# A change to a kernel

A Trainium2 kernel in raw Bass. Each change is traced through the code before it is run; then its result is given, and at the end why.

## The inputs

From the reference program:

~~~python
kernel_name = 'mk_adaln_attn_ffn_d2_seqx_r4_0f3c48'
~~~

The reference program's inputs, by name, type and shape:

~~~text
x: float32 [4, 512, 512]
fside_BxSxS_0: float32 [4, 512, 512]
cond_512: float32 [4, 128]
L0_cond_w: float32 [512]
L0_cond_u: float32 [512]
L0_attn_Wq: float32 [512, 512]
L0_attn_Wk: float32 [512, 512]
L0_attn_Wv: float32 [512, 512]
L0_attn_Wo: float32 [512, 512]
L0_attn_bo: float32 [512]
L0_cond2_w: float32 [512]
L0_cond2_u: float32 [512]
L0_ffn_rg_w: float32 [16, 512]
L0_ffn_ru_w: float32 [16, 512]
L0_ffn_extra_scale: float32 [16]
L0_ffn_extra_bias: float32 [16]
L0_ffn_Wg: float32 [16, 352, 512]
L0_ffn_Wu: float32 [16, 352, 512]
L0_ffn_Wd: float32 [16, 512, 352]
L0_ffn_Sg: float32 [704, 512]
L0_ffn_Su: float32 [704, 512]
L0_ffn_Sd: float32 [512, 704]
L1_cond_w: float32 [512]
L1_cond_u: float32 [512]
L1_attn_conv_w: float32 [512, 1, 4]
L1_attn_conv_b: float32 [512]
L1_attn_xproj_w: float32 [160, 512]
L1_attn_dtproj_w: float32 [512, 128]
L1_attn_dtproj_b: float32 [512]
L1_attn_A_log: float32 [512, 16]
L1_attn_D_skip: float32 [512]
L1_cond2_w: float32 [512]
L1_cond2_u: float32 [512]
L1_ffn_conv_w: float32 [512, 2]
L1_ffn_Wq: float32 [512, 256]
L1_ffn_Wk: float32 [512, 256]
L1_ffn_Wv: float32 [512, 512]
L1_ffn_Wg: float32 [512, 512]
L1_ffn_router_w: float32 [16, 32, 2]
L1_ffn_Wout: float32 [512, 512]
~~~

## The kernel

This version passes the check below. Parts that the changes do not touch are left out, as marked.

~~~python
from contextlib import ExitStack
import concourse.bass as bass
from concourse import mybir
F32 = mybir.dt.float32
I32 = mybir.dt.int32
U32 = mybir.dt.uint32
BF16 = mybir.dt.bfloat16
ALU = mybir.AluOpType
ACT = mybir.ActivationFunctionType
AX = mybir.AxisListType
ZERO = 1
P = 128
NB = 4
T = 512
C = 512
NC = C // P
NT = T // P
# ... lines 18 to 27 left out
TOPK = 4
I = 352
ISH = 704
NTOK = NB * T
TT = NTOK // P
NBLK = NTOK * TOPK // P + E
# ... lines 34 to 41 left out
        self.eng, self.sem, self.base, self.n = eng, sem, 0, 0
# ... lines 43 to 55 left out
def build(nc, io):
    ctx = ExitStack()
    with ctx:
        fresh = []
        def sem(name, stack=None):
            fresh.append((stack or ctx).enter_context(nc.semaphore(name)))
            return fresh[-1]
# ... lines 63 to 82 left out
        X = sb("X", [P, NK * T])
        ident = sb("ident", [P, P])
        par = sb("par", [P, NLAYER * NK, 4])
        tfs = sb("tfs", [P, NB])
        posk = sb("posk", [P, TT, TOPK], U32)
        wkk = sb("wkk", [P, TT, TOPK])
        banks = ctx.enter_context(nc.psum_tensor("bank", [P, 8, T], F32))
        psum = [banks[:, i, :] for i in range(8)]
        Xe = nc.dram_tensor("Xe_scratch", [NBLK * P, C], F32, kind="Internal").ap()
        Ye = nc.dram_tensor("Ye_scratch", [NBLK * P, C], F32, kind="Internal").ap()
        G_dram = nc.dram_tensor("G_scratch", [NLAYER * NK, P, T], F32, kind="Internal").ap()
# ... lines 94 to 183 left out
        with ExitStack() as st:
# ... lines 185 to 196 left out
            with nc.Block() as block:
# ... lines 198 to 217 left out
                def _(pool):
                    pool.memset(ones[:], 1.0).then_inc(c_pool, 1)
                    pool.memset(ident[:], 0.0).then_inc(c_pool, 1)
                    pool.wait_ge(c_pool, ZERO + 2)
                    pool.affine_select(out=ident[:], in_=ident[:], compare_op=ALU.not_equal, fill=1.0, base=0,
# ... lines 223 to 277 left out
        attention(nc, io, {**locals(), "sem": stage_sem, "pair": lambda n: [stage_sem(n + "0"), stage_sem(n + "1")]})
# ... lines 279 to 282 left out
def attention(nc, io, g):
    sb, sem, pair, X, ident, psum, G_dram = (g[k] for k in ("sb", "sem", "pair", "X", "ident", "psum", "G_dram"))
# ... lines 285 to 320 left out
    with ExitStack() as st:
# ... lines 322 to 363 left out
        with nc.Block() as block:
# ... lines 365 to 408 left out
            def _(pe):
# ... lines 410 to 453 left out
                def transposes(x, part):
                    qt = x % NT
                    for i, heads in list(enumerate(BUNCH[qt]))[2 * part:2 * part + 2]:
# ... lines 457 to 459 left out
                        for a, hh in enumerate(heads):
                            for kb in range(qt + 1):
                                at = (a * (qt + 1) + kb) * P
                                mm = pe.transpose(ps_t[q % 2][:, at:at + P], prob[hh][:, kb * P:kb * P + P], ident[:])
                        mm.then_inc(a_t, 1)
                def turn_sums(grp):
# ... lines 466 to 468 left out
                    for qt in range(NT):
                        mm = pe.transpose(ps_t[q % 2][:, qt * P:qt * P + P], rq[:, qt].rearrange("p h d -> p (h d)"),
                                          ident[:])
# ... lines 472 to 492 left out
                def head():
# ... lines 494 to 499 left out
                    for tt in range(NT):
                        product("v", 0, tt, ps_s[tt][:]).then_inc(a_h, 1)
# ... lines 502 to 520 left out
            def _(act):
# ... lines 522 to 524 left out
                def evict(x):
# ... lines 526 to 532 left out
                    elif kind == "k":
# ... lines 534 to 549 left out
                def sigmoid(b):
                    if b >= 2:
                        act.wait_ge(a_pr, ZERO + use_no["k", b - 2, NHG - 1] + 1)
                    act.activation(r[b % 2][:].rearrange("p c t -> p (c t)"), X[:, b * NC * T:(b + 1) * NC * T],
                                   ACT.Sigmoid).then_inc(a_sig, 1)
# ... lines 555 to 573 left out
                sigmoid(0)
# ... lines 575 to 578 left out
                for tt in range(NT):
                    evict_head(2 + tt, v[0][:, tt, :], ps_s[tt][:])
                wkv(EDGE)
                begun = EDGE + 1
                for x in range(STEPS):
# ... lines 584 to 594 left out
                    if x % ROW == 6 and x // ROW + 1 < NB:
                        sigmoid(x // ROW + 1)
# ... lines 597 to 599 left out
            def _(dve):
                own = Steps(dve, wk_own)
                own.n = FIRST * g["WKV_OWN"]
                def gated(b):
                    dve.wait_ge(a_g, ZERO + b * 16 + 16)
                    dve.wait_ge(a_sig, ZERO + b + 1)
                    rc = r[b % 2][:].rearrange("p c t -> p (c t)")
                    dve.scalar_tensor_tensor(rc, rc, tfs[:, b:b + 1], gt[:], ALU.mult, ALU.mult).then_inc(a_r, 1)
# ... lines 608 to 642 left out
                def add(b, m, bank):
                    xk = X[:, (b * NC + m) * T:(b * NC + m + 1) * T]
                    return dve.scalar_tensor_tensor(xk, bank, bo[:, m:m + 1], xk, ALU.add, ALU.add)
                gated(0)
                dve.wait_ge(a_mask, ZERO + 3)
                dve.tensor_copy(mask16[:], mask[:]).then_inc(a_m16, 1)
                dve.tensor_copy(ident16[:], ident[:]).then_inc(a_m16, 1)
# ... lines 650 to 659 left out
                for x in range(STEPS):
# ... lines 661 to 671 left out
                    if x % ROW == 8 and x // ROW + 1 < NB:
                        gated(x // ROW + 1)
# ... lines 674 to 681 left out
def experts(nc, io, g):
    sb, sem, pair, X, ident, psum, G_dram = (g[k] for k in ("sb", "sem", "pair", "X", "ident", "psum", "G_dram"))
    Xe, Ye, posk, wkk = (g[k] for k in ("Xe", "Ye", "posk", "wkk"))
    SJ = [(0, 128), (128, 128), (256, 128), (384, 128), (512, 96), (608, 96)]
    NSJ = len(SJ)
    with ExitStack() as keep:
# ... lines 688 to 713 left out
        with ExitStack() as st:
# ... lines 715 to 726 left out
            before = sb("before", [P, P], stack=st)
# ... lines 728 to 742 left out
            ps_g, ps_u, ps_y = psum[4:6], psum[6:8], psum[0:2]
            with nc.Block() as block:
# ... lines 745 to 763 left out
                def _(pool):
# ... lines 765 to 791 left out
                    for t in range(TT):
                        for k in range(TOPK):
# ... lines 794 to 797 left out
                    pool.wait_ge(m_sc, 16 * TT * TOPK)
                @block.tensor
                def _(pe):
                    def shared(b, base):
# ... lines 802 to 811 left out
                        for c in range(NC):
                            p = c % 2
                            pe.wait_ge(s_yf[p], ZERO + b * 2 + c // 2)
                            for j, (at, n) in enumerate(SJ):
                                mm = pe.matmul(ps_y[p][:], sd[0:n, j, c * P:c * P + P], hsh[0:n, j, :],
# ... lines 817 to 824 left out
                    for t in range(TT):
                        b, tt, p = t // NT, t % NT, t % 2
                        cols = slice(tt * P, tt * P + P)
# ... lines 828 to 832 left out
                        for c in range(NC):
                            mm = pe.transpose(ps_t[p][:, c * P:c * P + P], R[:, b * NC + c, cols], ident[:])
# ... lines 835 to 876 left out
                def _(dve):
# ... lines 878 to 891 left out
                    def add_shared(b):
                        for c in range(NC):
# ... lines 894 to 896 left out
                            dve.tensor_tensor(xk, xk, ps_y[p][:], ALU.add).then_inc(s_yf[p], 1)
# ... lines 898 to 922 left out
                    dve.tensor_scalar(flat["M"], flat["rank"], TOPK - 0.5, None, ALU.is_lt).then_inc(m_M, 1)
# ... lines 924 to 941 left out
                    for k in range(TOPK):
# ... lines 943 to 947 left out
                        own(dve.tensor_reduce(wkk[:, :, k], S["t1"], AX.X, ALU.add)); own.sync()
# ... lines 949 to 971 left out
        with ExitStack() as st:
# ... lines 973 to 982 left out
            ps_x, ps_g, ps_u, ps_h, ps_y = psum[0:2], psum[2:4], psum[4:6], psum[6], psum[7]
# ... lines 984 to 986 left out
            with nc.Block() as block:
# ... lines 988 to 1048 left out
                def _(pe):
                    def turn_x(m, q, i):
# ... lines 1051 to 1053 left out
                        for c in range(NC):
                            mm = pe.transpose(ps_x[p][:, c * P:c * P + P], xg[q][:, c * P:c * P + P], ident[:])
# ... lines 1056 to 1068 left out
                    def turn_h(n, m, p):
                        pe.wait_ge(b_h[p], ZERO + m + 1)
                        pe.wait_ge(b_hte, ZERO + n)
                        for j, (at, w) in enumerate(IJ):
                            mm = pe.transpose(ps_h[0:w, j * P:j * P + P], h[p][:, at:at + w], ident[:])
                        mm.then_inc(b_ht, 1)
                    def down(n, m, p, par):
                        pe.wait_ge(b_hte, ZERO + n + 1)
                        pe.wait_ge(b_ye, ZERO + n)
                        for j, (at, w) in enumerate(IJ):
                            mm = pe.matmul(ps_y[:], hT[p][0:w, j, :], wd[0:w, bass.ds(par * DW + j * C, C)],
# ... lines 1080 to 1104 left out
                    turn_h(NBLK - 1, NBLK // 2 - 1, 1)
                    down(NBLK - 1, NBLK // 2 - 1, 1, slot_of(NBLK - 1))
                @block.scalar
                def _(act):
                    def evict_x(n, m, p):
                        act.wait_ge(b_tx[p], ZERO + m + 1)
                        act.activation(xgT[p][:].rearrange("p c t -> p (c t)"), ps_x[p][:], ACT.Copy
                                       ).then_inc(b_xt[p], 1)
                    def evict_y(n, m, p):
                        act.wait_ge(b_y, ZERO + n + 1)
                        act.wait_ge(b_st[p], ZERO + m * 16)
                        act.activation(ys[p][:], ps_y[:], ACT.Copy).then_inc(b_ye, 1)
                    def body(i, tiles, first=False, last=False):
                        for q in range(UN):
                            n, m, p = i * UN + q, i * 2 + q // 2, q % 2
                            act.wait_ge(b_gate[p], ZERO + m + 1)
                            act.activation(sl[p][:], ps_g[p][:, 0:I], ACT.Silu).then_inc(b_sl[p], 1)
                            if q < UN - 1 or not last:
                                evict_x(n + 1, m + p, 1 - p)
                            if tiles and q % 2 == 0:
                                g["wkv_scalar"](act, wkv_at(i, q // 2)[0], q // 2)
                            if q or not first:
                                evict_y(n - 1, m - 1 + p, 1 - p)
                    evict_x(0, 0, 0)
                    body(0, True, first=True)
                    with act.Fori(1, WITH) as i:
                        body(i, True)
                    with act.Fori(WITH, NBLK // UN - 1) as i:
                        body(i, False)
                    body(NBLK // UN - 1, False, last=True)
                    evict_y(NBLK - 1, NBLK // 2 - 1, 1)
                @block.vector
                def _(dve):
                    own = Steps(dve, g["wk_own"])
                    own.n = g["own_after_router"]
                    def evict_h(n, m, p):
                        dve.wait_ge(b_ht, ZERO + n + 1)
                        own(dve.tensor_copy(hT[p][:, 0:2, :].rearrange("p c t -> p (c t)"), ps_h[:, 0:2 * P]))
                        w = IJ[2][1]
                        own.sync()
                        dve.tensor_copy(hT[p][0:w, 2, :], ps_h[0:w, 2 * P:3 * P]).then_inc(b_hte, 1)
                    def body(i, tiles, first=False):
                        for q in range(UN):
                            n, m, p = i * UN + q, i * 2 + q // 2, q % 2
                            if tiles and not p:
                                tile = g["wkv_vector"](dve, wkv_at(i, q // 2)[0], q // 2, wkv_at(i, q // 2)[1],
                                                       own, euv_here=True)
                            if q or not first:
                                evict_h(n - 1, m - 1 + p, 1 - p)
                            if tiles:
                                for _ in range(3 if p else 2):
                                    next(tile)
                            dve.wait_ge(b_sl[p], ZERO + m + 1)
                            dve.wait_ge(b_gu[p], ZERO + m + 1)
                            dve.tensor_tensor(h[p][:], sl[p][:], ps_u[p][:, 0:I], ALU.mult).then_inc(b_h[p], 1)
                            if tiles:
                                for _ in range(4):
                                    next(tile)
                    body(0, True, first=True)
                    for start, stop, tiles in ((1, WITH, True), (WITH, NBLK // UN - 1, False)):
                        with dve.Fori(start, stop) as i:
                            own.enter(i - start, UN + (2 * (g["WKV_OWN"] + 1) if tiles else 0))
                            body(i, tiles)
                            own.leave(stop - start)
                    body(NBLK // UN - 1, False)
                    evict_h(NBLK - 1, NBLK // 2 - 1, 1)
                    g["own_after_blocks"] = own.n
def state_space(nc, io, g):
    sb, sem, pair, X, ident, psum, G_dram = (g[k] for k in ("sb", "sem", "pair", "X", "ident", "psum", "G_dram"))
    C_dram = nc.dram_tensor("C_scratch", [NS, T], F32, kind="Internal").ap()
    RING = 4
    TAPS = 4
    PAD = TAPS - 1
    ALL = NB * NS
    W_CONV, W_DT, W_DL, W_BC, USES = 0, NC, NC + 1, 2 * NC + 1, 2 * NC + 2
    v_in, v_c, v_sig, v_r, v_u, v_x, v_bc, v_cst, v_du, v_dl, v_a, v_dg = (
        sem(n) for n in ("v_in", "v_c", "v_sig", "v_r", "v_u", "v_x", "v_bc", "v_cst", "v_du", "v_dl", "v_a", "v_dg"))
    v_g = [sem(f"v_g{b}") for b in range(NB)]
    v_w, v_soft, v_ln, v_skip = (sem(n) for n in ("v_w", "v_soft", "v_ln", "v_skip"))
    v_b, v_db = sem("v_b"), sem("v_db")
# ... lines 1185 to 1191 stand in the diff
    g["start"]()
    with ExitStack() as st:
        R = sb("v_R", [P, NK, PAD + T], stack=st)
        sig = sb("v_sigx", [P, NC, T], stack=st)
        u = sb("v_u", [P, NC, T], stack=st)
        du = sb("v_dut", [P, NC, T], stack=st)
        delta = [sb(f"v_delta{j}", [P, NC, T], stack=st) for j in range(2)]
        relu = sb("v_relu", [P, NC, T], stack=st)
        dtT = sb("v_dtT", [P, T], stack=st)
        bcT = sb("v_bcT", [P, T], stack=st)
        ring = [sb(f"v_c{j}", [P, T], stack=st) for j in range(RING)]
        dA, h, hC = ([sb(f"v_{n}{s}", [P, NC, T], stack=st) for s in range(2)] for n in ("dA", "h", "hC"))
        xw = sb("v_xw", [P, NC, DTR + 2 * NS], stack=st)
        dw = sb("v_dw", [P, C], stack=st)
        taps = sb("v_taps", [P, NC, TAPS], stack=st)
        cvec = sb("v_cvec", [P, 3, NC], stack=st)
        diag = sb("v_diag", [P, NC, TAPS, P], stack=st)
        ddiag = sb("v_ddiag", [P, NC, P], stack=st)
        alog = sb("v_alog", [P, NC, NS], stack=st)
        aexp = sb("v_aexp", [P, NC, NS], stack=st)
# ... lines 1212 to 1218 stand in the diff
                sp.dma_start(taps[:], io["taps"]).then_inc(v_in, 16)
                sp.dma_start(cvec[:], io["cvec"]).then_inc(v_in, 16)
                sp.dma_start(xw[:], io["xprojT"].rearrange("(c p) n -> p c n", p=P)).then_inc(v_in, 16)
                sp.dma_start(dw[:], io["dtprojT"]).then_inc(v_in, 16)
                sp.dma_start(alog[:], io["alog"]).then_inc(v_in, 16)
                for b in range(NB):
                    sp.dma_start(R[:, b * NC:b * NC + NC, PAD:],
                                 G_dram[2 * NK + b * NC:2 * NK + b * NC + NC].rearrange("c p t -> p c t")
                                 ).then_inc(v_g[b], 16)
                for b in range(NB):
                    sp.wait_ge(v_bc, ZERO + b + 1)
                    if b:
                        for slot in v_ring:
                            sp.wait_ge(slot, ZERO + b * (NS // RING) * 16)
                    sp.dma_start(C_dram, bcT[NS:2 * NS, :]).then_inc(v_cst, 16)
                    sp.wait_ge(v_cst, ZERO + b * 16 + 16)
                    for n in range(NS):
                        m = b * NS + n
                        if m >= RING:
                            sp.wait_ge(v_hc, ZERO + m + 1 - RING)
                        sp.dma_start(ring[n % RING][:], C_dram[n:n + 1].to_broadcast([P, T])
                                     ).then_inc(v_ring[n % RING], 16)
            @block.gpsimd
            def _(pool):
                pool.memset(R[:, :, 0:PAD], 0.0).then_inc(v_c, 1)
                pool.memset(bcT[:], 0.0).then_inc(v_c, 1)
# ... lines 1245 to 1251 stand in the diff
                            in_offset=bass.IndirectOffsetOnAxis(ap=posk[:, t, k:k + 1], axis=0),
                            bounds_check=NBLK * P - 1, oob_is_err=False).then_inc(d_y[p], 16)
                for m in range(ALL):
                    pool.wait_ge(v_ring[m % RING], ZERO + m // RING * 16 + 16)
                    if m >= 2:
                        pool.wait_ge(v_y, ZERO + m - 1)
                    pool.wait_ge(v_h, ZERO + m + 1)
                    pool.tensor_tensor(hC[m % 2][:], h[m % 2][:],
                                       ring[m % RING][:].rearrange("p (o t) -> p o t", o=1).to_broadcast([P, NC, T]),
                                       ALU.mult).then_inc(v_hc, 1)
            @block.tensor
# ... lines 1263 to 1276 stand in the diff
                        pe.wait_ge(v_u, ZERO + b * NC + c)
                    else:
                        pe.wait_ge(v_r, ZERO + b + 1)
                        if b:
                            pe.wait_ge(v_bc, ZERO + b)
                    for j in range(TAPS):
                        mm = pe.matmul(ps_w[:], diag[:, c, j, :], R[:, b * NC + c, j:j + T],
                                       start=j == 0, stop=j == TAPS - 1)
                    mm.then_inc(v_w, 1)
                def project_dt(b):
                    pe.wait_ge(v_u, ZERO + b * NC + NC)
                    for c in range(NC):
                        mm = pe.matmul(ps_w[:], xw[:, c, 0:DTR], u[:, c, :], start=c == 0, stop=c == NC - 1)
                    mm.then_inc(v_w, 1)
                def delta_of(b, c):
                    if c:
                        pe.wait_ge(v_soft, ZERO + (b * NC + c - 1) * 3 + 2)
                    else:
                        pe.wait_ge(v_x, ZERO + b + 1)
                    pe.matmul(ps_w[:], dw[:, c * P:c * P + P], dtT[:], start=True, stop=True).then_inc(v_w, 1)
                def project_bc(b):
                    pe.wait_ge(v_soft, ZERO + (b * NC + NC - 1) * 3 + 2)
                    for c in range(NC):
                        mm = pe.matmul(ps_w[0:2 * NS, :], xw[:, c, DTR:], u[:, c, :], start=c == 0, stop=c == NC - 1)
                    mm.then_inc(v_w, 1)
                def spread(m):
                    pe.wait_ge(v_bc, ZERO + m // NS + 1)
                    if m:
                        pe.wait_ge(v_db, ZERO + m)
                    n = m % NS
                    pe.matmul(ps_b[:], ident[:, n:n + 1].to_broadcast([P, P]), bcT[:], start=True, stop=True
                              ).then_inc(v_b, 1)
                def row(b):
                    for n in range(NS):
                        m = b * NS + n
                        if m + 2 < ALL:
                            spread(m + 2)
                        if n == 0:
                            if b:
                                pe.wait_ge(v_out, ZERO + b * NC)
                            else:
                                pe.wait_ge(d_x, ZERO + NB * NC)
                        pe.wait_ge(v_hc, ZERO + m + 1)
                        for c in range(NC):
                            mm = pe.matmul(ps_y[c][:], ident[:], hC[m % 2][:, c, :], start=n == 0, stop=n == NS - 1,
                                           skip_group_check=True)
                        mm.then_inc(v_y, 1)
                        if n == 1:
                            for c in range(NC):
                                mm = pe.matmul(ps_y[c][:], ddiag[:, c, :], u[:, c, :], start=False, stop=False,
                                               skip_group_check=True)
                            mm.then_inc(v_skip, 1)
                        if b + 1 < NB:
                            if 2 <= n < 2 + NC:
                                convolve(b + 1, n - 2)
                            elif n == 6:
                                project_dt(b + 1)
                            elif 7 <= n < 7 + NC:
                                delta_of(b + 1, n - 7)
                            elif n == 12:
                                project_bc(b + 1)
                pe.wait_ge(v_in, ZERO + 80)
# ... lines 1339 to 1352 stand in the diff
                    row(b)
            @block.scalar
            def _(act):
                def sigmoid(b):
                    act.wait_ge(d_x, ZERO + b * NC + NC)
                    if b:
                        act.wait_ge(v_r, ZERO + b)
                    act.activation(sig[:].rearrange("p c t -> p (c t)"), X[:, b * NC * T:(b + 1) * NC * T], ACT.Sigmoid
                                   ).then_inc(v_sig, 1)
                def convolved(b, c):
                    act.wait_ge(v_w, ZERO + b * USES + W_CONV + c + 1)
                    if c == 0 and b:
                        act.wait_ge(v_du, ZERO + b)
                        act.wait_ge(v_skip, ZERO + b)
                    act.activation(u[:, c, :], ps_w[:], ACT.Identity, bias=cvec[:, 0, c:c + 1]).then_inc(v_u, 1)
                def low_rank(b):
                    act.wait_ge(v_w, ZERO + b * USES + W_DT + 1)
                    act.activation(dtT[:], ps_w[:], ACT.Copy).then_inc(v_x, 1)
                def softplus(b, c):
                    i = b * NC + c
                    act.wait_ge(v_w, ZERO + b * USES + W_DL + c + 1)
                    if c == 0 and b:
                        act.wait_ge(v_dl, ZERO + b)
                        if b >= 2:
                            act.wait_ge(v_du, ZERO + b - 1)
                            act.wait_ge(v_da, ZERO + (b - 1) * NS)
                    act.activation(delta[b % 2][:, c, :], ps_w[:], ACT.Abs, bias=cvec[:, 1, c:c + 1]).then_inc(v_soft, 1)
                    act.activation(relu[:, c, :], ps_w[:], ACT.Relu, bias=cvec[:, 1, c:c + 1]).then_inc(v_soft, 1)
                    act.wait_ge(v_soft, ZERO + i * 3 + 2)
                    act.activation(delta[b % 2][:, c, :], delta[b % 2][:, c, :], ACT.Exp, scale=-1.0).then_inc(v_soft, 1)
                def logarithm(b):
                    act.wait_ge(v_soft, ZERO + (b + 1) * NC * 3)
                    act.activation(delta[b % 2][:], delta[b % 2][:], ACT.Ln, bias=1.0).then_inc(v_ln, 1)
                def input_output(b):
                    act.wait_ge(v_w, ZERO + b * USES + W_BC + 1)
                    if b:
                        act.wait_ge(v_b, ZERO + b * NS)
                        act.wait_ge(v_cst, ZERO + b * 16)
                    act.activation(bcT[0:2 * NS, :], ps_w[0:2 * NS, :], ACT.Copy).then_inc(v_bc, 1)
                def row(b):
                    act.wait_ge(v_dl, ZERO + b + 1)
                    for n in range(NS):
                        m = b * NS + n
                        if m >= 2:
                            act.wait_ge(v_h, ZERO + m - 1)
                        for c in range(NC):
                            ins = act.activation(dA[m % 2][:, c, :], delta[b % 2][:, c, :], ACT.Exp,
                                                 scale=A[:, c, n:n + 1])
                        ins.then_inc(v_da, 1)
                        if b + 1 < NB:
                            if 4 <= n < 4 + NC:
                                convolved(b + 1, n - 4)
                            elif n == 8:
                                low_rank(b + 1)
                            elif 9 <= n < 9 + NC:
                                softplus(b + 1, n - 9)
                            elif n == 13:
                                logarithm(b + 1)
                            elif n == 15:
                                input_output(b + 1)
                act.wait_ge(v_in, ZERO + 80)
                act.activation(aexp[:], alog[:], ACT.Exp).then_inc(v_a, 1)
# ... lines 1415 to 1432 stand in the diff
            def _(dve):
                own = Steps(dve, v_own)
                def row_of(b, c):
                    return X[:, (b * NC + c) * T:(b * NC + c + 1) * T]
                def add(b):
                    for done in d_done:
                        dve.wait_ge(done, ZERO + b + 1)
                    for c in range(NC):
                        dve.tensor_tensor(row_of(b, c), row_of(b, c), ps_y[c][:], ALU.add).then_inc(d_x, 1)
                def gated(b):
                    x = R[:, b * NC:b * NC + NC, PAD:]
                    dve.wait_ge(v_g[b], ZERO + 16)
                    dve.wait_ge(v_sig, ZERO + b + 1)
                    dve.scalar_tensor_tensor(x, x, g["tfs"][:, b:b + 1], sig[:], ALU.mult, ALU.mult).then_inc(v_r, 1)
                def delta_of(b):
                    dve.wait_ge(v_ln, ZERO + b + 1)
                    dve.tensor_tensor(delta[b % 2][:], relu[:], delta[b % 2][:], ALU.add).then_inc(v_dl, 1)
                def take(b):
                    dve.wait_ge(v_y, ZERO + b * NS + NS)
                    for c in range(NC):
                        dve.tensor_tensor(row_of(b, c), row_of(b, c), ps_y[c][:], ALU.add).then_inc(v_out, 1)
                def scan(m, c):
                    return dve.tensor_tensor_scan(h[m % 2][:, c, :], dA[m % 2][:, c, :], ps_d[c % 2][:], 0.0,
                                                  ALU.mult, ALU.add)
                def inject(m, c):
                    return dve.tensor_tensor(ps_d[c % 2][:], du[:, c, :], ps_b[:], ALU.mult)
                def row(b):
                    dve.wait_ge(v_u, ZERO + b * NC + NC)
                    dve.wait_ge(v_dl, ZERO + b + 1)
                    own.sync()
                    dve.tensor_tensor(du[:], delta[b % 2][:], u[:], ALU.mult).then_inc(v_du, 1)
                    dve.wait_ge(v_du, ZERO + b + 1)
                    for n in range(NS):
                        m = b * NS + n
                        dve.wait_ge(v_b, ZERO + m + 1)
                        if m:
                            dve.wait_ge(v_h, ZERO + m)
                        own(inject(m, 0))
                        own(inject(m, 1))
                        dve.wait_ge(v_da, ZERO + m + 1)
                        if m >= 2:
                            dve.wait_ge(v_hc, ZERO + m - 1)
                        own.sync()
                        own(scan(m, 0))
                        own.sync()
                        own(inject(m, 2))
                        own(scan(m, 1))
                        own.sync()
                        inject(m, 3).then_inc(v_db, 1)
                        own(scan(m, 2))
                        dve.wait_ge(v_db, ZERO + m + 1)
                        own.sync()
                        scan(m, 3).then_inc(v_h, 1)
                        if n == 1 and b:
                            take(b - 1)
                        if b + 1 < NB and n == 13:
                            delta_of(b + 1)
                dve.wait_ge(v_in, ZERO + 80)
                dve.wait_ge(v_c, ZERO + 1)
                for c in range(NC):
                    for j in range(TAPS):
                        dve.tensor_scalar(diag[:, c, j, :], ident[:], taps[:, c, j:j + 1], None, ALU.mult
                                          ).then_inc(v_dg, 1)
                for c in range(NC):
                    dve.tensor_scalar(ddiag[:, c, :], ident[:], cvec[:, 2, c:c + 1], None, ALU.mult).then_inc(v_dg, 1)
                for t in range(TT):
# ... lines 1499 to 1513 stand in the diff
                take(NB - 1)
def linear_attention(nc, io, g):
    sb, sem, pair, X, ident, psum, G_dram = (g[k] for k in ("sb", "sem", "pair", "X", "ident", "psum", "G_dram"))
    L = NB
    DK = C // 2
    HK, HV = DK // HEADS, C // HEADS
    f_in, f_g, f_sig, f_r, f_cv, f_xs, f_own, f_o, f_std, f_sc, f_d, f_st, f_var, f_out = (
        sem(n) for n in ("f_in", "f_g", "f_sig", "f_r", "f_cv", "f_xs", "f_own", "f_o", "f_std", "f_sc", "f_d",
                         "f_st", "f_var", "f_out"))
    f_p, f_pf = ([sem(f"{n}{j}") for j in range(4)] for n in ("f_p", "f_pf"))
    f_wt = [sem(f"f_wt{j}") for j in range(4)]
    f_t, f_te, f_w = (pair(n) for n in ("f_t", "f_te", "f_w"))
    g["start"]()
    with ExitStack() as st:
        wqk, wv, wg, wo = (sb(f"f_w{n}", [P, NC, C], stack=st) for n in ("qk", "v", "g", "o"))
        gt = sb("f_gt", [P, NK, P], stack=st)
        r = sb("f_rt", [P, NK, P], stack=st)
        cv = sb("f_conv", [P, NK, P], stack=st)
        xs = sb("f_xst", [P, NK, P], stack=st)
        qk = [sb(f"f_qk{j}", [P, L, 2 * DK], stack=st) for j in range(2)]
        v = [sb(f"f_v{j}", [P, L, C], stack=st) for j in range(2)]
        gate = [sb(f"f_gate{j}", [P, L, C], stack=st) for j in range(2)]
        ra = sb("f_ra", [P, L, 2 * HEADS, HK // 2], stack=st)
        rb = sb("f_rb", [P, L, 2 * HEADS, HK // 2], stack=st)
        rot = sb("f_rot", [P, L, 2 * HEADS, HK], stack=st)
        vw = sb("f_vw", [P, L, C], stack=st)
        o = sb("f_ot", [P, L, C], stack=st)
        oT = sb("f_oT", [P, NC, L * P], stack=st)
        xo = sb("f_xo", [P, NK, P], stack=st)
        cs = sb("f_cs", [P, 2, L, HK // 2], stack=st)
        taps = sb("f_taps", [P, NC, 2], stack=st)
        rr = sb("f_rr", [P, 2, C], stack=st)
        rd = sb("f_rd", [P, C], stack=st)
        eps = sb("f_eps", [P, 1], stack=st)
        tiny = {n: sb(f"f_{n}", [P, L * HEADS], stack=st) for n in
                ("dd", "ad", "sel", "sc_", "cnt", "rc", "fl", "mu", "var_", "std_", "rs")}
        same = sb("f_same", [P, L, L, HEADS], stack=st)
        dots = sb("f_dots", [P, L, L, HEADS], stack=st)
        ps_p, ps_t, ps_w = psum[0:4], psum[4:6], psum[6:8]
        JT = T // P
        with nc.Block() as block:
            @block.sync
            def _(sp):
                sp.dma_start(taps[:], io["ftaps"]).then_inc(f_in, 16)
                sp.dma_start(cs[:].rearrange("p a l d -> p (a l d)"), io["cs"].to_broadcast([P, 2 * L * HK // 2])
                             ).then_inc(f_in, 16)
                sp.dma_start(rr[:].rearrange("p a c -> p (a c)"), io["fr"].to_broadcast([P, 2 * C])).then_inc(f_in, 16)
                def load(t):
                    if t:
                        sp.wait_ge(f_r, ZERO + t * L)
                    sp.dma_start(gt[:], G_dram[3 * NK:4 * NK].rearrange("k p t -> p k t")[:, :, t * P:t * P + P]
                                 ).then_inc(f_g, 16)
                load(0)
                for i, (w, n) in enumerate(((wqk, "Wqk"), (wv, "fWv"), (wg, "fWg"), (wo, "fWout"))):
                    sp.dma_start(w[:], io[n].rearrange("(c p) n -> p c n", p=P)).then_inc(f_wt[i], 16)
                load(1)
                for t in range(JT):
                    if t + 2 < JT:
                        load(t + 2)
                    sp.wait_ge(f_out, ZERO + t * NC + NC)
                    sp.dma_start(io["out"].rearrange("k p t -> p k t")[:, :, t * P:t * P + P], xo[:]
                                 ).then_inc(f_st, 16)
                sp.wait_ge(f_st, ZERO + 16 * JT)
            @block.tensor
            def _(pe):
                def project(t):
                    pe.wait_ge(f_xs, ZERO + t + 1)
                    for l in range(L):
                        for j, w in enumerate((wqk, wv, wg)):
                            use = l * 3 + j
                            if not (t or l):
                                pe.wait_ge(f_wt[j], ZERO + 16)
                            if t or use >= 4:
                                pe.wait_ge(f_pf[use % 4], ZERO + t * 3 + use // 4)
                            for c in range(NC):
                                mm = pe.matmul(ps_p[use % 4][:], xs[:, l * NC + c, :], w[:, c, :],
                                               start=c == 0, stop=c == NC - 1)
                            mm.then_inc(f_p[use % 4], 1)
                def output(t):
                    pe.wait_ge(f_o, ZERO + t + 1)
                    for l in range(L):
                        if t or l >= 2:
                            pe.wait_ge(f_te[l % 2], ZERO + t * 2 + l // 2)
                        for c in range(NC):
                            mm = pe.transpose(ps_t[l % 2][:, c * P:c * P + P], o[:, l, c * P:c * P + P], ident[:])
# ... lines 1599 to 1615 left out
            def _(act):
                def sigmoid(t):
                    if t:
                        act.wait_ge(f_cv, ZERO + t * 2 * NC)
                    act.activation(r[:], X[:].rearrange("p (k t) -> p k t", k=NK)[:, :, t * P:t * P + P], ACT.Sigmoid
                                   ).then_inc(f_sig, 1)
# ... lines 1622 to 1624 left out
                def evict(t, use):
# ... lines 1626 to 1633 left out
                    elif j == 1:
# ... lines 1635 to 1638 left out
                sigmoid(0)
                silu(0)
                sigmoid(1)
# ... lines 1642 to 1644 left out
                for t in range(JT):
                    for use in range(3 * L):
                        if t + 1 < JT:
                            evict(t + 1, use)
                        if use == 3 and t + 2 < JT:
                            sigmoid(t + 2)
# ... lines 1651 to 1669 left out
            def _(dve):
# ... lines 1671 to 1679 left out
                def convolve(t):
                    dve.wait_ge(f_g, ZERO + t * 16 + 16)
                    dve.wait_ge(f_sig, ZERO + t + 1)
                    for l in range(L):
                        x, y = r[:, l * NC:(l + 1) * NC, :], gt[:, l * NC:(l + 1) * NC, :]
                        dve.scalar_tensor_tensor(x, x, g["tfs"][:, l:l + 1], y, ALU.mult, ALU.mult).then_inc(f_r, 1)
                    if t:
                        dve.wait_ge(f_xs, ZERO + t)
                    dve.wait_ge(f_r, ZERO + t * L + L)
                    for c in range(NC):
                        dve.tensor_scalar(cv[:, c::NC, :], r[:, c::NC, :], taps[:, c, 1:2], None, ALU.mult
                                          ).then_inc(f_cv, 1)
                    dve.wait_ge(f_cv, ZERO + t * 2 * NC + NC)
                    for c in range(NC):
                        dve.scalar_tensor_tensor(cv[:, NC + c::NC, :], r[:, c:NK - NC:NC, :], taps[:, c, 0:1],
                                                 cv[:, NC + c::NC, :], ALU.mult, ALU.add).then_inc(f_cv, 1)
                def add(t, m):
                    dve.wait_ge(f_w[m % 2], ZERO + t * 2 + m // 2 + 1)
                    if m == 0 and t:
                        dve.wait_ge(f_st, ZERO + t * 16)
                    dve.tensor_tensor(xo[:, m::NC, :],
                                      X[:].rearrange("p (k t) -> p k t", k=NK)[:, m::NC, t * P:t * P + P],
                                      ps_w[m % 2][:].rearrange("p (l t) -> p l t", l=L), ALU.add).then_inc(f_out, 1)
# ... lines 1703 to 1769 left out
                convolve(0)
                convolve(1)
                for t in range(JT):
                    attend(t)
                    if t + 2 < JT:
                        convolve(t + 2)
# ... lines 1776 to 1829 left out
~~~

## The check

Each version is built for the chip and then run in the instruction-level simulator with its race detector on. The run must end, and the outputs must be finite and agree with the reference within bounds. A version can fail by a data race, a semaphore race, a deadlock, NaN or inf, wrong values, a read of memory that it has not written, or a refusal by the build. The simulator fills memory that was never written with NaN and refuses most reads of bytes that still belong to an earlier tile.

## Change 1, to the kernel above

~~~diff
--- before.py
+++ after.py
@@ -1185,7 +1185,7 @@
     v_ring = [sem(f"v_ring{j}") for j in range(RING)]
     v_da, v_h, v_hc, v_y, v_out = (sem(n) for n in ("v_da", "v_h", "v_hc", "v_y", "v_out"))
     v_own = sem("v_own")
-    d_dg, d_done = ([sem(f"{n}{j}") for j in range(NT)] for n in ("d_dg", "d_done"))
+    d_mix, d_done = ([sem(f"{n}{j}") for j in range(NT)] for n in ("d_mix", "d_done"))
     d_y = [g["plain_sem"](f"d_y{j}") for j in range(NT)]
     d_x = sem("d_x")
     posk, wkk, Ye = g["posk"], g["wkk"], g["Ye"]
@@ -1212,7 +1212,7 @@
         A = sb("v_A", [P, NC, NS], stack=st)
         ps_y, ps_w, ps_b, ps_d = psum[0:4], psum[4], psum[5], psum[6:8]
         yk = [[a[:, k, :] for k in range(TOPK)] for a in (*h, *hC)]
-        dg = [[dA[j % 2][:, j // 2, k * P:(k + 1) * P] for k in range(TOPK)] for j in range(NT)]
+        mixed = [dA[j % 2][:, j // 2, :] for j in range(NT)]
         with nc.Block() as block:
             @block.sync
             def _(sp):
@@ -1245,7 +1245,7 @@
                 for t in range(TT):
                     p = t % NT
                     if t >= NT:
-                        pool.wait_ge(d_done[p], ZERO + t // NT)
+                        pool.wait_ge(d_mix[p], ZERO + t // NT * TOPK)
                     for k in range(TOPK):
                         pool.indirect_dma_start(
                             out=yk[p][k], out_offset=None, in_=Ye,
@@ -1263,14 +1263,11 @@
             def _(pe):
                 def combine(t):
                     b, tt = t // NT, t % NT
-                    pe.wait_ge(d_y[tt], 16 * TOPK * (b + 1))
-                    pe.wait_ge(d_dg[tt], ZERO + TOPK * (b + 1))
+                    pe.wait_ge(d_mix[tt], ZERO + TOPK * (b + 1))
                     if tt == 0 and b:
                         pe.wait_ge(d_x, ZERO + b * NC)
                     for c in range(NC):
-                        for k in range(TOPK):
-                            mm = pe.matmul(ps_y[c][:, tt * P:tt * P + P], yk[tt][k][:, c * P:c * P + P], dg[tt][k],
-                                           start=k == 0, stop=k == TOPK - 1)
+                        mm = pe.transpose(ps_y[c][:, tt * P:tt * P + P], mixed[tt][:, c * P:c * P + P], ident[:])
                     mm.then_inc(d_done[tt], 1)
                 def convolve(b, c):
                     if c:
@@ -1339,14 +1336,17 @@
                 pe.wait_ge(v_dg, ZERO + NC * TAPS + NC)
                 for t in range(TT):
                     combine(t)
-                    if 9 <= t < 9 + NC:
-                        convolve(0, t - 9)
-                    elif t == 13:
+                    if t in (5, 6):
+                        convolve(0, t * 2 - 10)
+                        convolve(0, t * 2 - 9)
+                    elif t == 7:
                         project_dt(0)
-                for c in range(NC):
-                    delta_of(0, c)
+                    elif t in (8, 9):
+                        delta_of(0, t * 2 - 16)
+                        delta_of(0, t * 2 - 15)
+                    elif t == 10:
+                        project_bc(0)
                 pe.wait_ge(v_c, ZERO + 2)
-                project_bc(0)
                 spread(0)
                 spread(1)
                 for b in range(NB):
@@ -1415,18 +1415,17 @@
                 act.wait_ge(v_a, ZERO + 1)
                 act.activation(A[:], aexp[:], ACT.Copy, scale=-1.0).then_inc(v_a, 1)
                 act.wait_ge(v_a, ZERO + 2)
-                for b in range(NB - 2):
-                    sigmoid(b)
+                sigmoid(0)
                 for c in range(NC):
                     convolved(0, c)
                 low_rank(0)
-                sigmoid(NB - 2)
                 for c in range(NC):
                     softplus(0, c)
                 logarithm(0)
-                sigmoid(NB - 1)
                 act.wait_ge(v_c, ZERO + 2)
                 input_output(0)
+                for b in range(1, NB):
+                    sigmoid(b)
                 for b in range(NB):
                     row(b)
             @block.vector
@@ -1499,15 +1498,23 @@
                     p, b = t % NT, t // NT
                     if b:
                         dve.wait_ge(d_done[p], ZERO + b)
-                    for k in range(TOPK):
-                        dve.tensor_scalar(dg[p][k], ident[:], wkk[:, t, k:k + 1], None, ALU.mult).then_inc(d_dg[p], 1)
-                    if t % NT == NT - 1 and b:
+                    dve.wait_ge(d_y[p], 16 * TOPK * (b + 1))
+                    dve.tensor_scalar(mixed[p], yk[p][0], wkk[:, t, 0:1], None, ALU.mult).then_inc(d_mix[p], 1)
+                    for k in range(1, TOPK):
+                        dve.wait_ge(d_mix[p], ZERO + TOPK * b + k)
+                        dve.scalar_tensor_tensor(mixed[p], yk[p][k], wkk[:, t, k:k + 1], mixed[p], ALU.mult, ALU.add
+                                                 ).then_inc(d_mix[p], 1)
+                    if t == NT - 1:
+                        add(0)
+                    elif t == NT:
+                        gated(0)
+                    elif p == 0 and b:
                         add(b - 1)
-                    if t % NT == 0 and b >= 2:
-                        gated(b - 2)
-                gated(NB - 2)
+                    elif p == 3:
+                        gated(b - 1)
+                    if t == 11:
+                        delta_of(0)
                 add(NB - 1)
-                delta_of(0)
                 gated(NB - 1)
                 for b in range(NB):
                     row(b)
~~~

### Trace

1. The diff, hunk by hunk.
 - Semaphores: `d_dg` becomes `d_mix`, four of them; `d_done` stays.
 - Views: `dg` goes; `mixed[j] = dA[j % 2][:, j // 2, :]`, [128, 512] fp32, four disjoint slices of dA.
 - Pool: the refill of `yk[p]` now waits on `d_mix[p]`, count `t // NT * TOPK`.
 - PE combine: the waits on `d_y` and `d_dg` become one on `d_mix`; 16 matmuls become 4 transposes of `mixed` into `ps_y` (banks 0-3).
 - PE start: the b=0 uses of `ps_w` move to t = 5..10.
 - ACT: `sigmoid(0)` first, then the b=0 chain, then sigmoid 1..3.
 - DVE: the weighted sum of four rows; `add`, `gated` and `delta_of(0)` are rescheduled in the t loop.

2. Operands of the mix. `dve.tensor_scalar(mixed[p], yk[p][0], wkk[:, t, 0:1], ...)` and `scalar_tensor_tensor(mixed[p], yk[p][k], wkk..., mixed[p], ...)` take fp32 SBUF tiles of 512 columns with a [P,1] scalar. All tiles start at partition 0, so the quadrant hang the Trainium skill describes for two SBUF inputs does not arise. The transpose takes a 128-column slice of `mixed` and `ident`, and writes 128 fp32 columns inside one bank. All legal. `mixed` is token by channel, and its transpose is channel by token, the same layout the old product gave.

3. Is the accumulation in `mixed` ordered on its own engine? k=1 waits for `d_mix[p] >= 4b+1`, k=2 for 4b+2, k=3 for 4b+3. Each RAW has its wait on the preceding increment.

4. Do the gathers and the mix protect each other? t=0: Pool fills `yk[0]` and `d_y[0]` reaches 64; DVE waits for 16*4*1 = 64. t=4: Pool waits for `d_mix[0] >= 4`, meaning all four reads are done; DVE waits for 128. t=12: Pool waits for 12, DVE for 256. The full count is awaited and nobody shares the slot's semaphore ahead of it. `mixed[p]` is rewritten only after `dve.wait_ge(d_done[p], ZERO + b)`, with the transposes in order ahead of that increment. Ordered.

5. Banks 0-3. `add(0)` waits for all `d_done >= 1` and brings `d_x` to 4; combine(4) waits for `d_x >= 4`. combine(8) waits for 8, supplied by `add(1)` at t=8 after mix(8). combine(12) waits for 12, from `add(2)` at t=12. The final `add(3)` gives 16, and PE row(0) waits for `NB * NC` = 16. No bank conflict and no cycle here.

6. The DVE schedule by hand, taking the if chain in order:
 - t=0,1,2: nothing.
 - t=3: `if t == NT - 1: add(0)`.
 - t=4: `elif t == NT: gated(0)`.
 - t=5,6: p is 1, 2; nothing.
 - t=7: t is neither 3 nor 4, p is not 0, and `elif p == 3: gated(b - 1)` holds with b=1, so `gated(0)` again.
 - t=8: `add(1)`. t=11: `gated(1)`, then `delta_of(0)`.
 - t=12: `add(2)`. t=15: `gated(2)`.
 - after: `add(3)`, `gated(3)`.
 Block 0 is gated twice, five calls for four blocks.

7. Is the second `gated(0)` harmless? Its body works in place: x is `R[:, 0:4, PAD:]`, and `scalar_tensor_tensor(x, x, tfs, sig[:], mult, mult)` multiplies x by tfs and the sigmoid again. Both waits, `v_g[0] >= 16` and `v_sig >= 1`, were already met. Nothing reloads R from `G_dram` between. So R block 0 holds its gate squared after t=7.

8. Who reads those bytes? PE at t=5 and t=6 runs `convolve(0, 0)` to `convolve(0, 3)`, with `pe.matmul(ps_w[:], diag[:, c, j, :], R[:, b * NC + c, j:j + T], ...)`. Its wait is `v_r >= 1`, met by the first gated(0) at t=4. Does anything hold DVE at t=7 until those matmuls end? Before the second gating DVE waits for:
 - t=5: `d_done[1] >= 1`, `d_y[1] >= 128`;
 - t=6: `d_done[2] >= 1`, `d_y[2] >= 128`;
 - t=7: `d_done[3] >= 1`, `d_y[3] >= 128`, and its own `d_mix[3]`.
 The `d_done` values come from combine(1), (2), (3), which precede the convolutions in PE's program. The gathers for t=5,6,7 are released by `d_mix` at 4, which is DVE's own work from t=1,2,3. No `v_w`, `v_u` or second-round `d_done` is among them. The write of R block 0 and the PE read have no order between them.

9. The other direction: does PE's reading wait for the second write? convolve(0, c>0) waits only for `v_u >= c`, whose increments come from ACT's `convolved`, fed by `v_w`. That leads back to PE's earlier convolutions, never to `v_r >= 2`. The pair is unordered both ways.

10. Does the extra `v_r` create a hang or another hazard? `sigmoid(1)` waits for `d_x >= 8`, which comes after t=7 on DVE, so sig is not replaced under the second read. `sigmoid(2)` has `v_r >= 2`, met already by the duplicate, yet `d_x >= 12` comes from t=12, after gated(1) at t=11. `sigmoid(3)` needs `d_x >= 16`, after gated(2). For `convolve(1, 0)` in row(0), `hC` needs `v_h`, which DVE gives after its whole start section, so gated(1) precedes it. All increments of `v_r` come from one engine in program order.

11. Progress of the start section. gated(0) at t=4 needs `sigmoid(0)`, which needs `d_x >= 4` from t=3. PE at t=5 needs `v_r`, present. project_dt(0) at t=7 needs `v_u >= 4`; delta_of at t=8 needs `v_x >= 1`; project_bc(0) at t=10 needs `v_soft >= 11`. ACT does these in that order. `v_w` counts 4, 5, 9, 10 match W_DT, W_DL, W_BC. DVE at t=11 needs `v_sig >= 2`, from `sigmoid(1)` after input_output(0), fed by PE at t=10, whose combine needs only mix(10). It then needs `v_ln`, also reached. No cycle.

12. Early `v_dl`: row(0) on ACT writes dA, which aliases `mixed`. `v_dl` is now 1 at t=11, before the last mixes. ACT reaches row(0) only after `sigmoid(3)`, which waits for `d_x >= 16`, after every `d_done`. That holds.

13. Weighing. The mix, gathers, banks and progress hold. The fault is the duplicate `gated(0)` at t=7: DVE rewrites R block 0 while PE's b=0 convolutions may read it, with no semaphore in either direction. The missing order is present on every schedule, so the race detector is expected to stop it. Values depend on timing: columns convolved after the rewrite would see the gate twice, so wrong values rank second. The forecast is a data race.

Verdict before the run: it fails with a data race (chance of passing: 3 in 100).

### Result

The version failed with a data race.

~~~text
RaceCondition: Single-core race (core 0)
WRITE(v_R) without proper synchronization with prior op READ(v_R) which is PE instruction #3996, but this WRITE is only synchronized with PE instructions through #3987.
Prior Instruction I-10549 :  PE Matmult wait:S[v_r]>=2 out=[dt.float32@bank_set+2048:[[4096, 128], [1, 512]]] in=[dt.float32@v_R_set:[[8240, 128], [1, 512]], dt.float32@v_diag_set:[[2048, 128], [1, 128]]] start_tensor_calc=True stop_tensor_calc=False tile_size=(128, 128) tile_position=(0, 0) 
Current Instruction I-11888 : DVE TensorScalarPtr wait:S[v_sig]>=2 out=[dt.float32@v_R_set+3:[[8240, 128], [515, 4], [1, 512]]] in=[dt.float32@v_R_set+3:[[8240, 128], [515, 4], [1, 512]], dt.float32@tfs_set:[[4, 128], [1, 1]], dt.float32@v_sigx_set:[[2048, 128], [1, 2048]]] op0=AluOpType.mult reverse0=False op1=AluOpType.mult reverse1=False apply_transpose=False is_tensor_scalar_addr=False is_scalar_tensor_tensor=True is_tensor_tensor_scan=False negate_second_output=False  update:S[v_r]++1
~~~

## Trying a fix

Steps 6 to 9 found it. The WRITE's `S[v_sig]>=2` and offset 3 are the repeated `gated(0)`; the READ's `S[v_r]>=2` is `convolve(0, 0)`, both counts including `ZERO`. `elif p == 3` must skip b = 1, since block 0 was gated at t = 4.

~~~diff
--- before.py
+++ after.py
@@ -1511,5 +1511,5 @@
                     elif p == 0 and b:
                         add(b - 1)
-                    elif p == 3:
+                    elif p == 3 and b > 1:
                         gated(b - 1)
                     if t == 11:
~~~

Blocks 0 to 3 are now gated once each, at t = 4, 11, 15 and after the loop, so block 0 stays fixed while PE reads it. `v_r` ends four above its start, and each `sigmoid(b)` still finds its count of b. `gated(1)` waits for `sigmoid(1)`, which needs only PE's t = 10 work, so no cycle appears. The rest risk is a second fault that the race hid, most likely in left-out lines. Chance of passing: 93 in 100.

The patched version passed the check.

The run confirms that gating each block once removes the reported race, and the check found no second fault behind it; the patched version was not run on a chip. The patch cures the fault and gives up nothing. Dropping the t = 4 call was another place, but its branch would have to stay, or `elif p == 0 and b` would call `add(0)` a second time at t = 4; block 0 would then be gated at t = 7 (not run). "needs only PE's t = 10 work" is too narrow: `sigmoid(1)` also waits for `add(1)` through `d_x` and for `v_r`.

## Why change 1 failed

The rule, from the message and the code, is that a write to bytes that another engine reads must be ordered with that read, by waits on one side or the other. The kernel before the change gated block 0 only once, at t=8, and PE read it after `v_r`. A chip could give wrong values: the Trainium skill's architecture overview calls unsynchronised access by parallel engines a real hazard, and some products could see the gate twice (not run).

The trace in hindsight. Step 6, the hand run of the if chain, decided it, and step 8 listed the DVE waits and found none that covers the convolutions; the message confirms both.

The wrong values ranked second in step 13 would come from the same duplicate, and the patched version passes the comparison with the reference. Neither deciding step rested on left-out lines.

To carry over. When a write is moved into an if/elif chain over a loop index, list every index at which each branch fires, check that each block is written as often as intended, and check that every such write is ordered with every read of its bytes on another engine.
